# Vector-engine waits in the attention phase: score waits moved ahead of the reciprocal, and repeated mask waits replaced by a small memset

A Trainium2 kernel in raw Bass, reviewed for correctness before it was run.

## The reference

~~~python
import numpy as np
import jax
import jax.numpy as jnp
def _softmax(x, axis=-1):
    return jax.nn.softmax(x, axis=axis)
def _gelu(x):
    return jax.nn.gelu(x, approximate=True)
def _silu(x):
    return jax.nn.silu(x)
def _sigmoid(x):
    return jax.nn.sigmoid(x)
def _layernorm(x, axis=-1, eps=1e-05):
    m = jnp.mean(x, axis=axis, keepdims=True)
    v = jnp.var(x, axis=axis, keepdims=True)
    return (x - m) / jnp.sqrt(v + eps)
def _scatter_add(tgt, idx, src, axis=0):
    return tgt.at[idx].add(src)
def _segment_sum(src, seg, n):
    return jax.ops.segment_sum(src, seg, n)
kernel_name = 'mk_xattn_ffn_d1_seqx_r2_d8b2bf'
def setup_inputs(seed: int=0):
    np.random.seed(seed)
    _w = jnp.asarray
    def _rec_inputs():
        import jax
        import jax.numpy as jnp
        _rk = jax.random.key(seed)
        x = -0.0002928 + 1 * jax.random.normal(jax.random.fold_in(_rk, 1), (8, 512, 512), jnp.float32)
        _lenS = 512 - jax.random.randint(jax.random.fold_in(_rk, 7), (8,), 0, max(1, 512 // 4) + 1, jnp.int32)
        _lenS2 = 512 - jax.random.randint(jax.random.fold_in(_rk, 8), (8,), 0, max(1, 512 // 4) + 1, jnp.int32)
        _ctx_1024P = jax.random.normal(jax.random.fold_in(_rk, 11), (8, 16, 512), jnp.float32)
        _ctx_1024c = jax.random.dirichlet(jax.random.fold_in(_rk, 511), 0.3 * jnp.ones((16,), jnp.float32), (8, 512))
        _ctx_1024t = jnp.einsum('bsk,bkd->bsd', _ctx_1024c, _ctx_1024P)
        _ctx_1024t = _ctx_1024t * jax.lax.rsqrt(jnp.mean(jnp.square(_ctx_1024t)) + 1e-12) * 0.953939
        ctx_1024 = -1.39393e-06 + 0.999914 * (_ctx_1024t + 0.3 * jax.random.normal(jax.random.fold_in(_rk, 611), (8, 512, 512), jnp.float32))
        return (x, ctx_1024)
    x, ctx_1024 = _rec_inputs()
    def _L0_xattn_setup():
        import jax, jax.numpy as jnp
        import numpy as np
        D_MODEL = 512
        NUM_HEADS = 16
        D_K = D_MODEL // NUM_HEADS
        LOCAL_WINDOW = 128
        SCALE = 1.0 / np.float32(np.sqrt(D_K))
        NEG = -1000000000.0
        def _band_mask(S):
            i = jnp.arange(S)
            diff = i[None, :] - i[:, None]
            half = LOCAL_WINDOW // 2
            return (diff >= -half) & (diff < half)
        key = jax.random.key(seed)
        ks = jax.random.split(key, 11)
        B, S, D = (2, 1024, D_MODEL)
        s = 1.0 / np.float32(np.sqrt(D))
        return {'query': jax.random.normal(ks[0], (B, S, D), jnp.float32), 'key': jax.random.normal(ks[1], (B, S, D), jnp.float32), 'value': jax.random.normal(ks[2], (B, S, D), jnp.float32), 'Wq': jax.random.normal(ks[3], (D, D), jnp.float32) * s, 'bq': jnp.zeros((D,), jnp.float32), 'Wk': jax.random.normal(ks[4], (D, D), jnp.float32) * s, 'bk': jnp.zeros((D,), jnp.float32), 'Wv': jax.random.normal(ks[5], (D, D), jnp.float32) * s, 'bv': jnp.zeros((D,), jnp.float32), 'Wo': jax.random.normal(ks[6], (D, D), jnp.float32) * s, 'bo': jnp.zeros((D,), jnp.float32)}
    _L0_xattn_all = _L0_xattn_setup()
    _L0_xattn_in = {k: v for k, v in _L0_xattn_all.items() if k in ('Wq', 'bq', 'Wk', 'bk', 'Wv', 'bv', 'Wo', 'bo')}
    del _L0_xattn_all
    def _L0_ffn_setup():
        import jax, jax.numpy as jnp
        import numpy as np
        EPS = 1e-08
        def _ste(x, q):
            return x + jax.lax.stop_gradient(q - x)
        def quant_act_uint8(x):
            s = jax.lax.stop_gradient(jnp.maximum(jnp.max(x), EPS)) / 255.0
            q = jnp.clip(jnp.round(x / s), 0.0, 255.0) * s
            return (_ste(x, q), s)
        def quant_weight_int8_perchannel(w):
            s = jax.lax.stop_gradient(jnp.maximum(jnp.max(jnp.abs(w), axis=1, keepdims=True), EPS)) / 127.0
            q = jnp.clip(jnp.round(w / s), -128.0, 127.0) * s
            return (_ste(w, q), s[:, 0])
        def quant_bias_int32(b, s_in, s_w):
            s = jax.lax.stop_gradient(s_in * s_w)
            q = jnp.round(b / s) * s
            return _ste(b, q)
        def quant_linear(x, w, b):
            xq, s_in = quant_act_uint8(x)
            wq, s_w = quant_weight_int8_perchannel(w)
            bq = quant_bias_int32(b, s_in, s_w)
            return jnp.einsum('btd,fd->btf', xq, wq) + bq
        key = jax.random.key(seed)
        k1, k2, k3, k4, k5 = jax.random.split(key, 5)
        B, S, D, F = (4, 1024, 512, 2048)
        return {'x': jax.random.normal(k1, (B, S, D), dtype=jnp.float32), 'w1': jax.random.normal(k2, (F, D), dtype=jnp.float32) * (1.0 / np.sqrt(D)), 'b1': jax.random.normal(k3, (F,), dtype=jnp.float32) * 0.01, 'w2': jax.random.normal(k4, (D, F), dtype=jnp.float32) * (1.0 / np.sqrt(F)), 'b2': jax.random.normal(k5, (D,), dtype=jnp.float32) * 0.01}
    _L0_ffn_all = _L0_ffn_setup()
    _L0_ffn_in = {k: v for k, v in _L0_ffn_all.items() if k in ('w1', 'b1', 'w2', 'b2')}
    del _L0_ffn_all
    return {'x': x, 'ctx_1024': ctx_1024, 'L0_xattn_Wq': _L0_xattn_in['Wq'], 'L0_xattn_bq': _L0_xattn_in['bq'], 'L0_xattn_Wk': _L0_xattn_in['Wk'], 'L0_xattn_bk': _L0_xattn_in['bk'], 'L0_xattn_Wv': _L0_xattn_in['Wv'], 'L0_xattn_bv': _L0_xattn_in['bv'], 'L0_xattn_Wo': _L0_xattn_in['Wo'], 'L0_xattn_bo': _L0_xattn_in['bo'], 'L0_ffn_w1': _L0_ffn_in['w1'], 'L0_ffn_b1': _L0_ffn_in['b1'], 'L0_ffn_w2': _L0_ffn_in['w2'], 'L0_ffn_b2': _L0_ffn_in['b2']}
def reference(x, ctx_1024, L0_xattn_Wq, L0_xattn_bq, L0_xattn_Wk, L0_xattn_bk, L0_xattn_Wv, L0_xattn_bv, L0_xattn_Wo, L0_xattn_bo, L0_ffn_w1, L0_ffn_b1, L0_ffn_w2, L0_ffn_b2):
    import jax
    import jax.numpy as jnp
    def _L0_xattn_ref(query, key, value, Wq, bq, Wk, bk, Wv, bv, Wo, bo):
        import jax, jax.numpy as jnp
        import numpy as np
        D_MODEL = 512
        NUM_HEADS = 16
        D_K = D_MODEL // NUM_HEADS
        LOCAL_WINDOW = 128
        SCALE = 1.0 / np.float32(np.sqrt(D_K))
        NEG = -1000000000.0
        def _band_mask(S):
            i = jnp.arange(S)
            diff = i[None, :] - i[:, None]
            half = LOCAL_WINDOW // 2
            return (diff >= -half) & (diff < half)
        B, S, D = query.shape
        H, dk = (NUM_HEADS, D_K)
        def proj(x, W, b):
            return (x @ W.T + b).reshape(B, S, H, dk).transpose(0, 2, 1, 3)
        Q = proj(query, Wq, bq)
        K = proj(key, Wk, bk)
        V = proj(value, Wv, bv)
        scores = jnp.einsum('bhqd,bhkd->bhqk', Q, K) * SCALE
        band = _band_mask(S)
        scores = jnp.where(band[None, None, :, :], scores, NEG)
        attn = jax.nn.softmax(scores, axis=-1)
        out = jnp.einsum('bhqk,bhkd->bhqd', attn, V)
        out = out.transpose(0, 2, 1, 3).reshape(B, S, D)
        return out @ Wo.T + bo
    def _L0_ffn_ref(x, w1, b1, w2, b2):
        import jax, jax.numpy as jnp
        import numpy as np
        EPS = 1e-08
        def _ste(x, q):
            return x + jax.lax.stop_gradient(q - x)
        def quant_act_uint8(x):
            s = jax.lax.stop_gradient(jnp.maximum(jnp.max(x), EPS)) / 255.0
            q = jnp.clip(jnp.round(x / s), 0.0, 255.0) * s
            return (_ste(x, q), s)
        def quant_weight_int8_perchannel(w):
            s = jax.lax.stop_gradient(jnp.maximum(jnp.max(jnp.abs(w), axis=1, keepdims=True), EPS)) / 127.0
            q = jnp.clip(jnp.round(w / s), -128.0, 127.0) * s
            return (_ste(w, q), s[:, 0])
        def quant_bias_int32(b, s_in, s_w):
            s = jax.lax.stop_gradient(s_in * s_w)
            q = jnp.round(b / s) * s
            return _ste(b, q)
        def quant_linear(x, w, b):
            xq, s_in = quant_act_uint8(x)
            wq, s_w = quant_weight_int8_perchannel(w)
            bq = quant_bias_int32(b, s_in, s_w)
            return jnp.einsum('btd,fd->btf', xq, wq) + bq
        h = jax.nn.relu(quant_linear(x, w1, b1))
        return quant_linear(h, w2, b2)
    x = x + _L0_xattn_ref(_layernorm(x, axis=-1), ctx_1024, ctx_1024, L0_xattn_Wq, L0_xattn_bq, L0_xattn_Wk, L0_xattn_bk, L0_xattn_Wv, L0_xattn_bv, L0_xattn_Wo, L0_xattn_bo)
    x = x + _L0_ffn_ref(_layernorm(x, axis=-1), L0_ffn_w1, L0_ffn_b1, L0_ffn_w2, L0_ffn_b2)
    return x
_drawn_inputs = setup_inputs
def setup_inputs(seed=0):
    import zlib
    import numpy as np
    out = dict(_drawn_inputs(seed))
    spreads = {'L0_xattn_bq': (0.0, 0.355),
     'L0_xattn_bk': (0.0, 0.8),
     'L0_xattn_bv': (0.0, 0.1),
     'L0_xattn_bo': (0.0, 0.1)}
    factors = {'L0_ffn_b1': 6.137, 'L0_ffn_b2': 7.28}
    for name, (base, spread) in spreads.items():
        noise = np.random.default_rng([zlib.crc32(name.encode()), seed]).standard_normal(out[name].shape)
        drawn = base * np.exp(spread * noise) if base else spread * noise
        out[name] = jnp.asarray(drawn.astype(out[name].dtype))
    for name, factor in factors.items():
        out[name] = (out[name] * factor).astype(out[name].dtype)
    return out
~~~

## The kernel before

This version passed the check below.

Parts that the change does not touch are left out, as marked.

~~~python
import math
from contextlib import ExitStack
import concourse.bass as bass
from concourse import mybir
ALU = mybir.AluOpType
ACT = mybir.ActivationFunctionType
AX = mybir.AxisListType
F32, F32R, BF16 = mybir.dt.float32, mybir.dt.float32r, mybir.dt.bfloat16
I32, U8, I8 = mybir.dt.int32, mybir.dt.uint8, mybir.dt.int8
BYTES = {F32: 4, F32R: 4, I32: 4, BF16: 2, U8: 1, I8: 1}
P = 128
HALF = 64
HEADS = 16
LN_EPS = 1e-5
Q_EPS = 1e-8
NEG = -1e30
LARGE = 3e38
class Count:
    def __init__(self, sem):
        self.sem, self.before, self.inside, self.turns = sem, 0, 0, 0
    def loop(self, i, each):
        self.before, self.inside, self.turns, self.each = self.before + self.inside, 0, i * each, each
    def end(self, trips):
        assert self.inside == self.each, (self.inside, self.each)
        self.before, self.inside, self.turns = self.before + self.each * trips, 0, 0
    def link(self, eng, instruction):
        instruction.then_inc(self.sem, 1)
        self.inside += 1
        eng.wait_ge(self.sem, self.turns + (self.before + self.inside))
def build(nc, x, ctx_in, wq, bq, wk, bk, wv, bv, wo, bo, w1, b1, w2, b2, out):
    B, S, D = x.shape
    F = w1.shape[0]
    DK = D // HEADS
    KT = D // P
    HG = P // DK
    TT = S // P
    FT = F // P
    NT = B * TT
    UN = KT * TT
    SCALE = 1.0 / math.sqrt(DK)
    assert (S, D, HG, TT) == (512, 512, 4, 4) and S % 512 == 0
    before_loop = ([("Wk", k) for k in range(KT)] + [("Wq", k) for k in range(KT)]
                   + [("C", t) for t in range(TT)] + [("X", t) for t in range(TT)]
                   + [("K", 0), ("Q", 0)] + [("Wv", k) for k in range(KT)]
                   + [("V", t) for t in range(TT)] + [("Wo", k) for k in range(KT)])
    fill = {0: [("K", 1)], 1: [("Q", 1)], 4: [("K", 2)], 5: [("Q", 2)], 8: [("K", 3)], 9: [("Q", 3)]}
    fill_next = {10: [("C", 0), ("C", 1)], 11: [("X", 0), ("X", 1)], 12: [("C", 2), ("C", 3)],
                 13: [("X", 2), ("X", 3)], 14: [("K", 0)], 15: [("Q", 0)]}
    vs, os_ = [("V", t) for t in range(TT)], [("O", t) for t in range(TT)]
    def slot_uses(u, last):
        return fill.get(u, []) + ([] if last else fill_next.get(u, []))
    def loop_uses(last):
        return [use for u in range(UN) for use in slot_uses(u, last)] + ([] if last else vs) + os_
    EACH = len(loop_uses(False))
    EACH_HI = EACH - TT
    BEFORE = len(before_loop)
    assert EACH % 2 == 0 and BEFORE % 2 == 0
    LAST_DONE = (B - 1) * EACH + BEFORE + len(loop_uses(True))
    def use_number(b, use, last=False):
        return b * EACH + (BEFORE + loop_uses(last).index(use))
    def hi_number(b, use, last=False):
        return b * EACH_HI + (BEFORE + loop_uses(last).index(use))
    with ExitStack() as stack:
        def sem(name):
            return stack.enter_context(nc.semaphore(name))
        start = (nc.sbuf_base + 31) // 32 * 32
        at = [start]
        def sb(name, shape, dt, where=None):
            size = (math.prod(shape[1:]) * BYTES[dt] + 31) // 32 * 32
            here = at[0] if where is None else where
            if where is None:
                at[0] += size
            return nc.alloc_sbuf_tensor_at(name, shape, dt, offset=here)
        ident = sb("ident", [P, P], F32)
        ident_b = sb("ident_b", [P, P], BF16)
        x1_mean_var = sb("x1_mean_var", [P, NT, 2], F32)
        x1_max = sb("x1_max", [P, NT], F32)
        phase = at[0]
        bq_c, bk_c, bv_c = (sb(n, [P, KT], F32) for n in ("bq_c", "bk_c", "bv_c"))
        bo_row = sb("bo_row", [P, D], F32)
        mask = sb("mask", [P, 2, 2 * P], BF16)
        weights = at[0]
        W = {n: [sb(f"W{n}T_{part}", [P, KT, D], F32R) for part in ("hi", "lo")] for n in "qkvo"}
        xT = [sb(f"xT_{part}", [P, KT, S], F32R) for part in ("hi", "lo")]
        cT = [sb(f"cT_{part}", [P, KT, S], F32R) for part in ("hi", "lo")]
        qT = [sb(f"qT_{part}", [P, 2, S], F32R) for part in ("hi", "lo")]
        kB = [[sb(f"kB{r}_{part}", [P, HG, S], F32R) for part in ("hi", "lo")] for r in range(2)]
        vN = [sb(f"v_{part}", [P, TT, D], F32R) for part in ("hi", "lo")]
        probs_at = at[0]
        probs = sb("probs", [P, 2, HG, 2 * P], F32)
        turned_at = at[0]
        pT = [sb(f"pT_{part}", [P, 2, HG * P], F32R) for part in ("hi", "lo")]
        attn_at = at[0]
        aT = [sb(f"aT_{part}", [P, KT, S], F32R) for part in ("hi", "lo")]
        x_nat = sb("x_nat", [P, TT, D], F32)
        c_nat = sb("c_nat", [P, 2, D], F32)
        res = sb("res", [P, 2, D], F32)
        neg_max = sb("neg_max", [P, 2, HG], F32)
        row_sum = sb("row_sum", [P, 2, HG], F32)
        recip = sb("recip", [P, P], F32)
        recipT = sb("recipT", [P, P], F32)
        attn = sb("attn", [P, P], F32)
        stats6 = sb("stats6", [P, TT, 6], F32)
        mean_var = sb("mean_var", [P, TT, 2], F32)
        rs_v = sb("rs_v", [P, TT], F32)
        rs_y = sb("rs_y", [P, TT], I32)
        rs_t = sb("rs_t", [P, TT], F32)
        res_stats = sb("res_stats", [P, TT, 6], F32)
        res_mv = sb("res_mv", [P, TT, 2], F32)
        res_max = sb("res_max", [P, TT], F32)
        w_nat = {n: sb(f"w_nat_{n}", [P, KT, D], F32, where)
                 for n, where in (("k", probs_at), ("q", attn_at), ("v", attn_at + KT * D * 4), ("o", turned_at))}
        at[0] = phase
        w1T = sb("w1T", [P, KT, F], BF16)
        w2T = sb("w2T", [P, FT, D], BF16)
        xqT = sb("xqT", [P, KT, B * S], BF16)
        hq_at = at[0]
        hq = [sb(f"hq{r}", [P, FT, S], BF16) for r in range(2)]
        w1_nat = sb("w1_nat", [P, FT, D], F32, hq_at)
        w2_nat = sb("w2_nat", [P, KT, F], F32)
        w8 = sb("w8", [P, 2, D], I8)
        wb = sb("wb", [P, 2, D], BF16)
        h8 = sb("h8", [P, 4, S], U8)
        x1_in = sb("x1_in", [P, 4, D], F32)
        xq8 = sb("xq8", [P, 2, D], U8)
        xqb = sb("xqb", [P, 2, D], BF16)
        x1_res = sb("x1_res", [P, 2, TT, D], F32)
        scaled = sb("scaled", [P, 2, D], F32)
        y_out = sb("y_out", [P, 2, D], F32)
        scale2_row = sb("scale2_row", [P, D], F32)
        b2_row = sb("b2_row", [P, D], F32)
        rnd_a = sb("rnd_a", [P, D], F32)
        rnd_b = sb("rnd_b", [P, D], F32)
        rnd_c = sb("rnd_c", [P, D], F32)
        s_w2_wide = sb("s_w2_wide", [P, KT, P], F32)
        b1_c = sb("b1_c", [P, FT], F32)
        sc = sb("sc", [P, 16], F32)
        g_xmax, g_xall, s_in, inv_in, g_hmax, g_hall, s_h, inv_h = (sc[:, i:i + 1] for i in range(8))
        n_v = sb("n_v", [P, NT], F32)
        n_y = sb("n_y", [P, NT], I32)
        n_t = sb("n_t", [P, NT], F32)
        n_a = sb("n_a", [P, NT], F32)
        am1, s_w1, inv_w1 = (sb(n, [P, FT], F32) for n in ("am1", "s_w1", "inv_w1"))
        am2, s_w2, inv_w2 = (sb(n, [P, KT], F32) for n in ("am2", "s_w2", "inv_w2"))
        acc_max = sb("acc_max", [P, FT, B], F32)
        acc_top, s1, b1q, h_scale, h_bias = (sb(n, [P, FT], F32) for n in ("acc_top", "s1", "b1q", "h_scale", "h_bias"))
        banks = stack.enter_context(nc.psum_tensor("banks", [P, 8, 512], F32))
        score_bank = [banks[:, i, :] for i in (0, 1)]
        turn_bank = [banks[:, i, :] for i in (2, 3)]
        value_bank = banks[:, 4, :]
        recip_bank = banks[:, 5, 0:P]
        work_bank = [banks[:, i, :] for i in (6, 7)]
        x1_dram = nc.dram_tensor("x1_rows", (NT, P, D), F32, kind="Internal").ap()
        w_in = {n: sem(f"w_in_{n}") for n in "qkvo"}
        small_in = sem("small_in")
        x_in = sem("x_in")
        c_in = [sem("c_in0"), sem("c_in1")]
        res_in = [sem("res_in0"), sem("res_in1")]
        x1_out = [sem("x1_out0"), sem("x1_out1")]
        ident_zero = sem("ident_zero")
        ident_ready = sem("ident_ready")
        mask_ready = sem("mask_ready")
        x_normed = sem("x_normed")
        work_ready = sem("work_ready")
        work_hi = sem("work_hi")
        work_done = sem("work_done")
        scores_ready = sem("scores_ready")
        masked = sem("masked")
        probs_ready = sem("probs_ready")
        turned_ready = sem("turned_ready")
        pT_hi = sem("pT_hi")
        pT_lo = sem("pT_lo")
# ... lines 173 to 209 left out
        def _(sp):
            def load_wrapping(dst, b, signal):
                sp.dma_start(dst[0:HALF], x_rows(b, S - HALF, HALF)).then_inc(signal, 16)
                sp.dma_start(dst[HALF:P], x_rows(b, 0, HALF)).then_inc(signal, 16)
            def x_rows(b, first, n):
                return x[bass.ds(b, 1), first:first + n, :].rearrange("b r d -> (b r) d")
            def c_rows(b, t):
                return ctx_in[bass.ds(b, 1), t * P:(t + 1) * P, :].rearrange("b r d -> (b r) d")
            def load_x(b):
                load_wrapping(x_nat[:, 0, :], b, x_in)
# ... lines 220 to 247 left out
            def batch(b, last):
                if not last:
                    sp.wait_ge(work_ready, b * EACH + BEFORE)
                    load_x(b + 1)
                    load_c(b + 1, 0)
                    load_c(b + 1, 1)
                for t in (0, 1):
                    sp.wait_ge(x1_out[t], b * 32)
                    load_res(b, t)
                if not last:
                    for t in (2, 3):
                        sp.wait_ge(work_ready, use_number(b, ("C", t - 2)) + 1)
# ... lines 260 to 314 left out
        def _(pool):
# ... lines 316 to 328 left out
            pool.affine_select(out=mask[:, 1, :], in_=mask[:, 1, :], compare_op=ALU.is_gt, fill=NEG,
                               base=P, pattern=[[-1, 2 * P]], channel_multiplier=1).then_inc(mask_ready, 1)
            pool.wait_ge(small_in, 64)
            def batch(b):
# ... lines 333 to 353 left out
        def _(pe):
# ... lines 355 to 362 left out
            def pair(two, *index):
                return tuple(part[index] for part in two)
            every = slice(None)
            def cut(i, n=P):
                return slice(i * n, (i + 1) * n)
            def work(use, number, parity, b, seen):
                kind, i = use
                bank = work_bank[parity]
                if not (isinstance(number, int) and number < 2):
                    pe.wait_ge(work_done, number - 1)
                if kind[0] == "W":
# ... lines 374 to 401 left out
            def scores(b, u, seen):
                c, j = divmod(u, TT)
                seen([("K", c), ("Q", c)])
                for half in range(2):
                    if not (isinstance(b, int) and b == 0 and u == 0):
                        pe.wait_ge(masked, b * 2 * UN + (2 * (u - 1) + half + 1))
                    bank = score_bank[half][:, :].rearrange("p (h k) -> p h k", h=2)
                    n = 0
                    for qp, kp in ((0, 0), (0, 1), (1, 0)):
                        k = kB[c % 2][kp][:, 2 * half:2 * half + 2, :]
                        if j == 0:
                            k = k.rearrange("p h (a n) -> p h a n", a=TT)[:, :, 0:TT:TT - 1, :]
                            o = score_bank[half][:, :].rearrange("p (h a k) -> p h a k", h=2, a=2)
                        else:
                            k, o = k[:, :, (j - 1) * P:(j + 1) * P], bank
                        mm = pe.matmul(o, qT[qp][:, c % 2, cut(j)], k, start=(n == 0), stop=(n == 2))
                        n += 1
                    mm.then_inc(scores_ready, 1)
            def turn_probs(b, u):
                pe.wait_ge(probs_ready, b * UN + (u + 1))
                for i in range(2):
                    pe.wait_ge(pT_lo, b * 2 * UN + max(0, 2 * (u - 1) + i + 1))
                    for h in range(HG):
                        tr = pe.transpose(turn_bank[i][:, cut(h)], probs[:, u % 2, h, cut(i)], ident[:, :])
                    tr.then_inc(turned_ready, 1)
            def values(b, u, seen):
                c, j = divmod(u, TT)
                tiles = (0, TT - 1) if j == 0 else (j - 1, j)
                seen([("V", TT - 1)])
                if not (isinstance(b, int) and b == 0 and u == 0):
                    pe.wait_ge(values_taken, b * UN + u)
                pe.wait_ge(pT_lo, b * 2 * UN + (2 * u + 2))
                three(value_bank, lambda i: pair(vN, every, tiles[i], cut(c)),
                      lambda i: pair(pT, every, i, every), range(2), values_ready)
            def turn_recip(b, u):
                pe.wait_ge(recip_ready, b * UN + (u + 1))
                if not (isinstance(b, int) and b == 0 and u == 0):
                    pe.wait_ge(recipT_taken, b * UN + u)
                pe.transpose(recip_bank, recip[:, :], ident[:, :]).then_inc(recipT_ready, 1)
# ... lines 441 to 447 left out
            def batch(b, last):
                mine = loop_uses(last)
                parity = {use: n % 2 for n, use in enumerate(mine)}
                def seen_at(position):
                    def seen(uses):
# ... lines 453 to 455 left out
                        else:
                            pe.wait_ge(work_done, b * EACH + BEFORE)
                    return seen
                at_use = 0
                for u in range(UN):
# ... lines 461 to 470 left out
                values(b, UN - 1, seen_at(0))
                if not last:
                    for use in vs[:2]:
                        work(use, use_number(b, use), parity[use], b + 1, seen_at(at_use))
# ... lines 475 to 485 left out
            def turn_tile(src, number, parity):
                bank = work_bank[parity].bitcast(BF16)
                pe.wait_ge(int_bf16, number + 1)
                if not (isinstance(number, int) and number < 2):
                    pe.wait_ge(int_placed, number - 1)
                for k in range(4):
# ... lines 492 to 498 left out
            def first_product_max(n, last):
                pe.wait_ge(int_placed, n * TT + (FT + TT))
                for f in range(FT):
                    if not (isinstance(n, int) and n == 0 and f < 4):
                        pe.wait_ge(acc1_taken, n * FT + (f - 3))
                    for k in range(KT):
                        mm = pe.matmul(banks[:, f % 4, :], w1T[:, k, cut(f)], xqT[:, k, bass.ds(n * S, S)],
                                       start=(k == 0), stop=(k == KT - 1))
                    mm.then_inc(acc1_ready, 1)
                    if f % 4 == 3 and not last:
                        t = f // 4
                        turn_tile(xqb, n * TT + (FT + TT + t), t % 2)
# ... lines 511 to 514 left out
            INTS = FT + NT
# ... lines 516 to 523 left out
            def hidden(n):
                for f in range(FT):
                    if not (isinstance(n, int) and n == 0 and f < 4):
                        pe.wait_ge(h8_ready, n * FT + (f - 3))
                    for k in range(KT):
# ... lines 529 to 531 left out
            def outputs(n, r):
                pe.wait_ge(hq_ready, n * FT + FT)
                for t in range(TT):
                    if not (isinstance(n, int) and n == 0 and t < 2):
                        pe.wait_ge(sum_taken, n * TT + (t - 1))
                    for f in range(FT):
# ... lines 538 to 550 left out
        def _(act):
            def hi_part(dst, src, bias=None):
                return act.activation(dst, src, ACT.Identity, bias=0.0 if bias is None else bias)
            def place_of(use, two):
                kind, i = use
                return {"X": xT, "C": cT}[kind][two][:, :, i * P:(i + 1) * P]
            def take_hi(use, number_hi, number, parity):
                kind, i = use
# ... lines 559 to 580 left out
            def turned_hi(b, u):
                if not (isinstance(b, int) and b == 0 and u == 0):
                    act.wait_ge(values_ready, b * UN + u)
                for i in range(2):
                    act.wait_ge(turned_ready, b * 2 * UN + (2 * u + i + 1))
                    hi_part(pT[0][:, i, :], turn_bank[i]).then_inc(pT_hi, 1)
            def recip_copy(b, u):
                act.wait_ge(recipT_ready, b * UN + (u + 1))
                if not (isinstance(b, int) and b == 0 and u == 0):
                    act.wait_ge(values_taken, b * UN + u)
                act.copy(recipT[:, :], recip_bank).then_inc(recipT_taken, 1)
            def attn_high(b, u):
                c, j = divmod(u, TT)
                act.wait_ge(values_taken, b * UN + (u + 1))
                hi_part(aT[0][:, c, j * P:(j + 1) * P], attn[:, :], bv_c[:, c:c + 1]).then_inc(attn_hi, 1)
            act.wait_ge(small_in, 64)
            for n, use in enumerate(before_loop):
                take_hi(use, n, n, n % 2)
                if use == ("V", TT - 1):
                    exps(0, 0)
            def batch(b, last):
                mine = loop_uses(last)
                for u in range(UN):
                    turned_hi(b, u)
                    if u > 0:
                        attn_high(b, u - 1)
                    if u + 1 < UN:
                        exps(b, u + 1)
                    for use in slot_uses(u, last):
                        take_hi(use, hi_number(b, use, last), use_number(b, use, last), mine.index(use) % 2)
                    recip_copy(b, u)
                attn_high(b, UN - 1)
                if not last:
                    for use in vs:
                        take_hi(use, hi_number(b, use), use_number(b, use), mine.index(use) % 2)
                    exps(b + 1, 0)
            with act.Fori(0, B - 1) as b:
                batch(b, False)
            batch(B - 1, True)
            def to_bf16(dst, src, number, parity):
                act.wait_ge(int8_ready, number + 1)
                if not (isinstance(number, int) and number < 2):
                    act.wait_ge(int_turned, number - 1)
                act.copy(dst[:, parity, :], src[:, parity, :]).then_inc(int_bf16, 1)
            for m in range(FT):
                to_bf16(wb, w8, m, m % 2)
            for t in range(TT):
                to_bf16(xqb, xq8, FT + t, t % 2)
            with act.Fori(0, B - 1) as n:
                for t in range(TT):
                    to_bf16(xqb, xq8, n * TT + (FT + TT + t), t % 2)
            for m in range(KT * FT // 4):
                to_bf16(wb, w8, FT + NT + m, m % 2)
            act.wait_ge(rows_ready, 1)
            def hidden_all(n):
                for f in range(FT):
                    act.wait_ge(acc2_ready, n * FT + (f + 1))
                    if not (isinstance(n, int) and n == 0 and f < 4):
                        act.wait_ge(hq_ready, n * FT + (f - 3))
                    act.activation(h8[:, f % 4, :], banks[:, f % 4, :], ACT.Relu, bias=h_bias[:, f:f + 1],
                                   scale=h_scale[:, f:f + 1]).then_inc(h8_ready, 1)
            hidden_all(0)
            with act.Fori(1, B) as n:
                hidden_all(n)
        @block.vector
        def _(dve):
            own = Count(dve_own)
            def link(instruction):
                own.link(dve, instruction)
            def constants_stand():
                dve.wait_ge(mask_ready, 1)
            def as_f32(ap):
                return ap.bitcast(F32)
            def lo_part(dst, src, hi, bias=None):
                if bias is None:
                    return dve.tensor_tensor(dst, src, as_f32(hi), ALU.subtract)
                return dve.scalar_tensor_tensor(out=dst, in0=src, scalar=bias, in1=as_f32(hi),
                                                op0=ALU.add, op1=ALU.subtract)
            def inverse_root(v, y, t):
                yf = y.bitcast(F32)
                link(dve.tensor_scalar(y, v.bitcast(I32), -0.5, 1597463007.0, ALU.mult, ALU.add))
                for _ in range(4):
                    link(dve.scalar_tensor_tensor(out=t, in0=yf, scalar=-0.5, in1=yf, op0=ALU.mult, op1=ALU.mult))
                    link(dve.tensor_tensor(t, t, v, ALU.mult))
                    link(dve.scalar_tensor_tensor(out=yf, in0=t, scalar=1.5, in1=yf, op0=ALU.add, op1=ALU.mult))
            def x_stats(b):
                dve.wait_ge(x_in, b * 48 + 48)
                for t in range(TT):
                    last = dve.bn_stats(stats6[:, t, :], x_nat[:, t, :])
                link(last)
                for t in range(TT):
                    constants_stand()
                    last = dve.bn_aggr(mean_var[:, t, :], stats6[:, t, :])
                link(last)
                link(dve.tensor_scalar(rs_v[:, :], mean_var[:, :, 1], LN_EPS, None, ALU.add))
            def x_norm(b):
                for t in range(TT):
                    last = dve.tensor_scalar(x_nat[:, t, :], x_nat[:, t, :], mean_var[:, t, 0:1],
                                             rs_y[:, t:t + 1].bitcast(F32), ALU.subtract, ALU.mult)
                last.then_inc(x_normed, 1)
            def take_lo(use, number_hi, number, parity, b):
                kind, i = use
                bank = work_bank[parity]
                if kind != "O":
                    dve.wait_ge(work_hi, number_hi + 1)
                if kind[0] == "W":
                    lo_part(W[kind[1]][1][:, i, :], bank, W[kind[1]][0][:, i, :]).then_inc(work_done, 1)
                elif kind in "CX":
                    two = {"X": xT, "C": cT}[kind]
                    cols = slice(i * P, (i + 1) * P)
                    lo_part(two[1][:, :, cols], bank.rearrange("p (k n) -> p k n", k=KT), two[0][:, :, cols]
                            ).then_inc(work_done, 1)
                elif kind == "Q":
                    lo_part(qT[1][:, i % 2, :], bank, qT[0][:, i % 2, :], bq_c[:, i:i + 1]).then_inc(work_done, 1)
                elif kind == "K":
                    for h in range(HG):
                        r = slice(h * DK, (h + 1) * DK)
                        last = lo_part(kB[i % 2][1][r, h, :], bank[r, :], kB[i % 2][0][r, h, :], bk_c[r, i:i + 1])
                    last.then_inc(work_done, 1)
                elif kind == "V":
                    lo_part(vN[1][:, i, :], bank, vN[0][:, i, :]).then_inc(work_done, 1)
                else:
                    dve.wait_ge(work_ready, number + 1)
                    dve.wait_ge(res_biased, b * TT + (i + 1))
                    constants_stand()
                    dve.tensor_tensor_reduce(res[:, i % 2, :], bank, res[:, i % 2, :], 1.0, -LARGE, ALU.add, ALU.max,
                                             res_max[:, i:i + 1]).then_inc(work_done, 1)
                    dve.wait_ge(work_done, number + 1)
                    link(dve.bn_stats(res_stats[:, i, :], res[:, i % 2, :]))
                    constants_stand()
                    dve.bn_aggr(res_mv[:, i, :], res_stats[:, i, :]).then_inc(x1_ready, 1)
            def mask_scores(b, u):
                r, m = u % 2, (0 if u % TT == 0 else 1)
                if not (isinstance(b, int) and b == 0 and u < 2):
                    dve.wait_ge(turned_ready, b * 2 * UN + 2 * (u - 1))
                for half in range(2):
                    dve.wait_ge(scores_ready, b * 2 * UN + (2 * u + half + 1))
                    constants_stand()
                    for h in range(2):
                        hh = 2 * half + h
                        last = dve.tensor_tensor_reduce(probs[:, r, hh, :], score_bank[half][:, h * 2 * P:(h + 1) * 2 * P],
                                                        mask[:, m, :], -SCALE, LARGE, ALU.add, ALU.min,
                                                        neg_max[:, r, hh:hh + 1])
                    last.then_inc(masked, 1)
            def reciprocal(b, u):
                dve.wait_ge(probs_ready, b * UN + (u + 1))
                if not (isinstance(b, int) and b == 0 and u == 0):
                    dve.wait_ge(recipT_ready, b * UN + u)
                dve.reciprocal(recip[:, :].rearrange("p (h d) -> p h d", h=HG),
                               row_sum[:, u % 2, :].unsqueeze(2).to_broadcast([P, HG, DK])).then_inc(recip_ready, 1)
            def turned_low(b, u):
                for i in range(2):
                    dve.wait_ge(pT_hi, b * 2 * UN + (2 * u + i + 1))
                    lo_part(pT[1][:, i, :], turn_bank[i], pT[0][:, i, :]).then_inc(pT_lo, 1)
            def take_values(b, u):
                dve.wait_ge(values_ready, b * UN + (u + 1))
                dve.wait_ge(recipT_taken, b * UN + (u + 1))
                if not (isinstance(b, int) and b == 0 and u == 0):
                    dve.wait_ge(attn_hi, b * UN + u)
                    dve.wait_ge(attn_lo, b * UN + u)
                for h in range(HG):
                    r = slice(h * DK, (h + 1) * DK)
                    last = dve.tensor_tensor(attn[r, :], value_bank[r, h * P:(h + 1) * P], recipT[r, :], ALU.mult)
                last.then_inc(values_taken, 1)
            def attn_low(b, u):
                c, j = divmod(u, TT)
                cols = slice(j * P, (j + 1) * P)
                dve.wait_ge(attn_hi, b * UN + (u + 1))
                lo_part(aT[1][:, c, cols], attn[:, :], aT[0][:, c, cols], bv_c[:, c:c + 1]).then_inc(attn_lo, 1)
            for r in range(2):
                for part in range(2):
                    last = dve.memset(as_f32(kB[r][part][:, :, :]), 0.0)
            link(last)
            x_stats(0)
            inverse_root(rs_v[:, :], rs_y[:, :], rs_t[:, :])
            x_norm(0)
            dve.wait_ge(mask_ready, 1)
            dve.wait_ge(small_in, 64)
            for n, use in enumerate(before_loop):
                take_lo(use, n, n, n % 2, 0)
                if use == ("V", TT - 1):
                    mask_scores(0, 0)
            def batch(b, last):
                mine = loop_uses(last)
                for u in range(UN):
                    reciprocal(b, u)
                    if u + 1 < UN:
                        mask_scores(b, u + 1)
                    if u > 0:
                        take_values(b, u - 1)
                    turned_low(b, u)
                    if u > 0:
                        attn_low(b, u - 1)
                    if not last:
                        if u == 4:
                            x_stats(b + 1)
                        if u == 5:
                            inverse_root(rs_v[:, :], rs_y[:, :], rs_t[:, :])
                        if u == 7:
                            x_norm(b + 1)
                    for use in slot_uses(u, last):
                        take_lo(use, hi_number(b, use, last), use_number(b, use, last), mine.index(use) % 2, b)
                take_values(b, UN - 1)
                attn_low(b, UN - 1)
                if not last:
                    for use in vs:
                        take_lo(use, hi_number(b, use), use_number(b, use), mine.index(use) % 2, b)
                    mask_scores(b + 1, 0)
                for use in os_:
                    take_lo(use, None, use_number(b, use, last), mine.index(use) % 2, b)
                dve.wait_ge(x1_ready, b * TT + TT)
                dve.tensor_copy(x1_max[:, bass.ds(b * TT, TT)], res_max[:, :])
                link(dve.tensor_copy(x1_mean_var[:, bass.ds(b * TT, TT), :], res_mv[:, :, :]))
            with dve.Fori(0, B - 1) as b:
                own.loop(b, 3 + 13 + TT + 1)
                batch(b, False)
                own.end(B - 1)
            batch(B - 1, True)
            link(dve.tensor_scalar(n_v[:, :], x1_mean_var[:, :, 1], LN_EPS, None, ALU.add))
            inverse_root(n_v[:, :], n_y[:, :], n_t[:, :])
            n_r = n_y[:, :].bitcast(F32)
            link(dve.tensor_tensor(n_t[:, :], x1_max[:, :], x1_mean_var[:, :, 0], ALU.subtract))
            link(dve.tensor_tensor(n_t[:, :], n_t[:, :], n_r, ALU.mult))
            dve.tensor_reduce(g_xmax, n_t[:, :], AX.X, ALU.max).then_inc(xmax_ready, 1)
            for m in range(FT):
                if m % 4 == 0:
                    dve.wait_ge(w1_in, 64)
                last = dve.tensor_reduce(am1[:, m:m + 1], w1_nat[:, m, :], AX.X, ALU.max, apply_absolute_value=True)
            link(last)
            link(dve.tensor_scalar(s_w1[:, :], am1[:, :], Q_EPS, 1.0 / 127.0, ALU.max, ALU.mult))
            link(dve.reciprocal(inv_w1[:, :], s_w1[:, :]))
            def round_ints(dst, src, number, parity, *how):
                if not (isinstance(number, int) and number < 2):
                    dve.wait_ge(int_bf16, number - 1)
                dve.tensor_scalar(dst[:, parity, :], src, *how).then_inc(int8_ready, 1)
            def place_ints(dst, number, parity):
                dve.wait_ge(int_turned, number + 1)
                dve.tensor_copy(dst, work_bank[parity].bitcast(BF16)[:, 0:4 * P].rearrange("p (k n) -> p k n", k=4)
                                ).then_inc(int_placed, 1)
            def w1_place(m):
                place_ints(w1T[:, :, m * P:(m + 1) * P], m, m % 2)
            for m in range(FT):
                round_ints(w8, w1_nat[:, m, :], m, m % 2, inv_w1[:, m:m + 1], None, ALU.mult)
                if m > 0:
                    w1_place(m - 1)
            w1_place(FT - 1)
            dve.wait_ge(xmax_all, 1)
            link(dve.tensor_scalar(s_in, g_xall, Q_EPS, 1.0 / 255.0, ALU.max, ALU.mult))
            link(dve.reciprocal(inv_in, s_in))
            link(dve.tensor_scalar(n_a[:, :], n_r, inv_in, None, ALU.mult))
            def x_round(i, t):
                dve.wait_ge(x1_back[t], i * 16 + 16)
                col = i * TT + t
                round_ints(xq8, x1_in[:, t, :], i * TT + (FT + t), t % 2, x1_mean_var[:, bass.ds(col, 1), 0],
                           n_a[:, bass.ds(col, 1)], ALU.subtract, ALU.mult)
            def x_place(i, t):
                place_ints(xqT[:, :, bass.ds(i * S + t * P, P)], i * TT + (FT + t), t % 2)
            for t in range(TT):
                x_round(0, t)
                x_place(0, t)
            def first_max(n, last):
                for f in range(FT):
                    if f % 4 == 0 and not last:
                        x_round(n + 1, f // 4)
                    dve.wait_ge(acc1_ready, n * FT + (f + 1))
                    dve.tensor_reduce(acc_max[:, f, bass.ds(n, 1)], banks[:, f % 4, :], AX.X, ALU.max
                                      ).then_inc(acc1_taken, 1)
                    if f % 4 == 3 and not last:
                        x_place(n + 1, f // 4)
            with dve.Fori(0, B - 1) as n:
# ... lines 851 to 878 left out
            INTS = FT + NT
# ... lines 880 to 897 left out
            def hidden(n, r):
                for f in range(FT):
                    dve.wait_ge(h8_ready, n * FT + (f + 1))
                    if f == 0 and not (isinstance(n, int) and n < 2):
                        dve.wait_ge(sum_ready, (n - 1) * TT)
                    dve.tensor_copy(hq[r][:, f, :], h8[:, f % 4, :]).then_inc(hq_ready, 1)
# ... lines 904 to 925 left out
INPUTS = ["x", "ctx_1024", "L0_xattn_Wq", "L0_xattn_bq", "L0_xattn_Wk", "L0_xattn_bk", "L0_xattn_Wv", "L0_xattn_bv",
          "L0_xattn_Wo", "L0_xattn_bo", "L0_ffn_w1", "L0_ffn_b1", "L0_ffn_w2", "L0_ffn_b2"]
def kernel(**inputs):
# ... lines 929 to 933 left out
    for name in INPUTS:
        a = np.ascontiguousarray(inputs[name])
        arrays[f"in_{name}"] = a
        args.append(nc.dram_tensor(f"in_{name}", a.shape, mybir.dt.from_np(a.dtype), kind="ExternalInput").ap())
    args.append(nc.dram_tensor("out_0", inputs["x"].shape, F32, kind="ExternalOutput").ap())
    build(nc, *args)
    r = run_bass_kernel_spmd(nc, [arrays], core_ids=[0])
    return r.results[0]["out_0"]
~~~

## The change

The Vector engine waited on `mask_ready` again before every half of `mask_scores`, every O tile's `tensor_tensor_reduce` and every `bn_aggr`, although the mask is built only once. The change drops those repeated waits. It gathers the score waits of a unit into `wait_for_scores`, issued ahead of `reciprocal`, so that the four masking instructions follow with no wait between them. Where a wait must still stand directly before such an instruction, a one-column memset into `spare` takes it, and `Count.link` is split so that signalling and waiting can be used separately.

~~~diff
--- before.py
+++ after.py
@@ -23,11 +23,13 @@
     def end(self, trips):
         assert self.inside == self.each, (self.inside, self.each)
         self.before, self.inside, self.turns = self.before + self.each * trips, 0, 0
     def link(self, eng, instruction):
+        eng.wait_ge(*self.signal(instruction))
+    def signal(self, instruction):
         instruction.then_inc(self.sem, 1)
         self.inside += 1
-        eng.wait_ge(self.sem, self.turns + (self.before + self.inside))
+        return self.sem, self.turns + (self.before + self.inside)
 def build(nc, x, ctx_in, wq, bq, wk, bk, wv, bv, wo, bo, w1, b1, w2, b2, out):
     B, S, D = x.shape
     F = w1.shape[0]
     DK = D // HEADS
@@ -104,8 +106,9 @@
         mean_var = sb("mean_var", [P, TT, 2], F32)
         rs_v = sb("rs_v", [P, TT], F32)
         rs_y = sb("rs_y", [P, TT], I32)
         rs_t = sb("rs_t", [P, TT], F32)
+        spare = sb("spare", [P, 1], F32)
         res_stats = sb("res_stats", [P, TT, 6], F32)
         res_mv = sb("res_mv", [P, TT, 2], F32)
         res_max = sb("res_max", [P, TT], F32)
         w_nat = {n: sb(f"w_nat_{n}", [P, KT, D], F32, where)
@@ -646,10 +649,10 @@
         def _(dve):
             own = Count(dve_own)
             def link(instruction):
                 own.link(dve, instruction)
-            def constants_stand():
-                dve.wait_ge(mask_ready, 1)
+            def carry_waits():
+                dve.memset(spare[:, 0:1], 0.0)
             def as_f32(ap):
                 return ap.bitcast(F32)
             def lo_part(dst, src, hi, bias=None):
                 if bias is None:
@@ -667,10 +670,10 @@
                 dve.wait_ge(x_in, b * 48 + 48)
                 for t in range(TT):
                     last = dve.bn_stats(stats6[:, t, :], x_nat[:, t, :])
                 link(last)
+                carry_waits()
                 for t in range(TT):
-                    constants_stand()
                     last = dve.bn_aggr(mean_var[:, t, :], stats6[:, t, :])
                 link(last)
                 link(dve.tensor_scalar(rs_v[:, :], mean_var[:, :, 1], LN_EPS, None, ALU.add))
             def x_norm(b):
@@ -701,22 +704,22 @@
                     lo_part(vN[1][:, i, :], bank, vN[0][:, i, :]).then_inc(work_done, 1)
                 else:
                     dve.wait_ge(work_ready, number + 1)
                     dve.wait_ge(res_biased, b * TT + (i + 1))
-                    constants_stand()
+                    carry_waits()
                     dve.tensor_tensor_reduce(res[:, i % 2, :], bank, res[:, i % 2, :], 1.0, -LARGE, ALU.add, ALU.max,
                                              res_max[:, i:i + 1]).then_inc(work_done, 1)
                     dve.wait_ge(work_done, number + 1)
                     link(dve.bn_stats(res_stats[:, i, :], res[:, i % 2, :]))
-                    constants_stand()
+                    carry_waits()
                     dve.bn_aggr(res_mv[:, i, :], res_stats[:, i, :]).then_inc(x1_ready, 1)
+            def wait_for_scores(b, u):
+                if not (isinstance(b, int) and b == 0 and u < 2):
+                    dve.wait_ge(turned_ready, b * 2 * UN + 2 * (u - 1))
+                dve.wait_ge(scores_ready, b * 2 * UN + (2 * u + 2))
             def mask_scores(b, u):
                 r, m = u % 2, (0 if u % TT == 0 else 1)
-                if not (isinstance(b, int) and b == 0 and u < 2):
-                    dve.wait_ge(turned_ready, b * 2 * UN + 2 * (u - 1))
                 for half in range(2):
-                    dve.wait_ge(scores_ready, b * 2 * UN + (2 * u + half + 1))
-                    constants_stand()
                     for h in range(2):
                         hh = 2 * half + h
                         last = dve.tensor_tensor_reduce(probs[:, r, hh, :], score_bank[half][:, h * 2 * P:(h + 1) * 2 * P],
                                                         mask[:, m, :], -SCALE, LARGE, ALU.add, ALU.min,
@@ -758,12 +761,15 @@
             dve.wait_ge(small_in, 64)
             for n, use in enumerate(before_loop):
                 take_lo(use, n, n, n % 2, 0)
                 if use == ("V", TT - 1):
+                    wait_for_scores(0, 0)
                     mask_scores(0, 0)
             def batch(b, last):
                 mine = loop_uses(last)
                 for u in range(UN):
+                    if u + 1 < UN:
+                        wait_for_scores(b, u + 1)
                     reciprocal(b, u)
                     if u + 1 < UN:
                         mask_scores(b, u + 1)
                     if u > 0:
@@ -784,8 +790,10 @@
                 attn_low(b, UN - 1)
                 if not last:
                     for use in vs:
                         take_lo(use, hi_number(b, use), use_number(b, use), mine.index(use) % 2, b)
+                    wait_for_scores(b + 1, 0)
+                    carry_waits()
                     mask_scores(b + 1, 0)
                 for use in os_:
                     take_lo(use, None, use_number(b, use, last), mine.index(use) % 2, b)
                 dve.wait_ge(x1_ready, b * TT + TT)
~~~

## The check

The check is the build for the chip, then a run in the instruction-level simulator with its race detector on. The run must end, and the outputs must be finite and agree with the reference within bounds. The ways it can end:

A. it passes
B. a data race: two accesses to the same memory (SBUF, PSUM or DRAM) that nothing orders, a PSUM bank conflict among them
C. a semaphore race: a wait that different increments can meet, or an increment or clear that is not ordered with a wait and can change what the wait sees
D. deadlock or hang: instructions wait on each other for ever, whether the build finds the cycle, the simulator stops, or the run times out
E. NaN or inf turns up in an output or on the way
F. wrong values: finite, but they differ from the reference by more than the check allows
G. a read of memory that was never written or still holds another tile's data, or an access out of bounds
H. the build refuses the kernel: no space, an operand or instruction that the hardware rules do not allow, or a check of the builder such as low-precision accumulation
I. the chip stops the program with an error

## The review, before the run

**Moved score waits (deadlock).** `wait_for_scores(b, u + 1)` now precedes `reciprocal(b, u)`.
- It needs `scores(b, u+1)` and `turn_probs(b, u-1)` from the PE.
- Apart from the `work_done` wait for K and Q, both halves of those scores wait only on `masked` up to `2*u + half + 1`, which are the increments of `mask_scores(b, u)`, one DVE turn earlier. Waiting for both halves at once therefore closes no cycle.
- K and Q for the next c are placed in slots 0/1, 4/5 and 8/9, well before units 4, 8 and 12.
- A cycle would need `turn_recip(b, u)` ahead of `scores(b, u+1)` in the PE stream. Those lines are not shown, but ACT's `recip_copy(b, u)` ends its unit, so the PE transpose most likely does too.

**Semaphore counts.** `scores_ready` still rises by 2 per unit, and the single wait `b*2*UN + 2*u + 2` covers both halves. `link` still adds one increment and one wait. The memsets signal nothing, so `own.loop(b, 3 + 13 + TT + 1)` stays exact.

**Mask.** The `dve.wait_ge(mask_ready, 1)` before the `before_loop` pass remains and covers every later read. `x_stats(0)` never needed the mask.

**Waits carried by the memset.** The DVE queue is in order. Once the memset has taken the `own`, `res_biased` or `scores_ready` wait, the following `bn_aggr` or `tensor_tensor_reduce` is behind it. `mask_scores(0, 0)` has no memset, but its one wait has a constant threshold, as the old mask wait had.

**Space.** `spare` adds 32 bytes. Phase one comes to about 211,136 bytes plus the base, under the roughly 212,992 usable. Phase two ends well below the address of `spare`, so nothing overlays it.

**`spare` itself.** This place deserves the least trust. Every `carry_waits()` writes the same column with `dve.memset(spare[:, 0:1], 0.0)`, without an increment. Two such writes are ordered by semaphore only if the DVE waits on the completion of something issued at or after the first.
- Inside one O tile this holds. The first memset precedes the reduce, and `dve.wait_ge(work_done, number + 1)` waits for that reduce.
- In `x_stats` the `link(last)` after `bn_aggr` does the same.
- Between O tiles it does not. Tile 0 ends with memset, then `bn_aggr(...).then_inc(x1_ready, 1)`, with no wait on `x1_ready`. Tile 1 waits on `work_ready` and `res_biased`, then writes `spare` again.
- The PE's work for O1 waits for `work_done >= number - 1`, which reaches back only to V3 or, in the last batch, to the use two places before. The residual bias for tile 1 has no evident dependence on tile 0's `bn_aggr`. Neither path carries the completion of tile 0's second memset.
- The memset before `mask_scores(b + 1, 0)` and the first one of O0 are a second such pair. `masked` is not waited on by the DVE, and O0 needs only V2 and the attention tiles.

These are write-after-write pairs on one engine. The values are equal and nobody reads them, so the numbers cannot suffer; the question is what the detector accepts. The code treats program order as insufficient. Dependent DVE operations are linked, and `take_values` waits on the DVE's own `attn_lo` before overwriting `attn`, a same-engine write-after-read. The Trainium skill (VectorE: DVE Perf Modes) says the drain between operations is no data-visibility fence for a same-engine read-after-write. A detector that applies the same rule to any overlapping pair reports `spare`. One that exempts in-order writes by one engine lets it pass, and then nothing else here fails.

**Numerics and uninitialised reads.** The arithmetic is unchanged, and `spare` is never read.

Chances: A 0.38, B 0.47, C 0.02, D 0.06, E 0.01, F 0.01, G 0.01, H 0.03, I 0.01.

Forecast: B.

## The result

The version failed with a data race.

~~~text
RaceCondition: Single-core race (core 0)
WRITE(spare_96) without proper synchronization with prior op WRITE(spare_96) which is DVE instruction #380, but this WRITE is only synchronized with DVE instructions through #378.
Prior Instruction I-5545 : DVE Memset wait:S[scores_ready]>=R[DVE_tmp_5542] out=[dt.float32@spare_96_set:[[1, 128], [1, 1]]] mode=Const constant=0 
Current Instruction I-5560 : DVE Memset wait:S[res_biased]>=R[DVE_tmp_5557] out=[dt.float32@spare_96_set:[[1, 128], [1, 1]]] mode=Const constant=0 
~~~

## The repair

A later version passed the same check. Against the failing version:

~~~diff
--- before.py
+++ after.py
@@ -101,19 +101,19 @@
         row_sum = sb("row_sum", [P, 2, HG], F32)
         recip = sb("recip", [P, P], F32)
         recipT = sb("recipT", [P, P], F32)
         attn = sb("attn", [P, P], F32)
         stats6 = sb("stats6", [P, TT, 6], F32)
         mean_var = sb("mean_var", [P, TT, 2], F32)
         rs_v = sb("rs_v", [P, TT], F32)
         rs_y = sb("rs_y", [P, TT], I32)
         rs_t = sb("rs_t", [P, TT], F32)
-        spare = sb("spare", [P, 1], F32)
+        spare = sb("spare", [P, 2 + 2 * TT], F32)
         res_stats = sb("res_stats", [P, TT, 6], F32)
         res_mv = sb("res_mv", [P, TT, 2], F32)
         res_max = sb("res_max", [P, TT], F32)
         w_nat = {n: sb(f"w_nat_{n}", [P, KT, D], F32, where)
                  for n, where in (("k", probs_at), ("q", attn_at), ("v", attn_at + KT * D * 4), ("o", turned_at))}
         at[0] = phase
         w1T = sb("w1T", [P, KT, F], BF16)
         w2T = sb("w2T", [P, FT, D], BF16)
         xqT = sb("xqT", [P, KT, B * S], BF16)
@@ -644,20 +644,20 @@
                                    scale=h_scale[:, f:f + 1]).then_inc(h8_ready, 1)
             hidden_all(0)
             with act.Fori(1, B) as n:
                 hidden_all(n)
         @block.vector
         def _(dve):
             own = Count(dve_own)
             def link(instruction):
                 own.link(dve, instruction)
-            def carry_waits():
-                dve.memset(spare[:, 0:1], 0.0)
+            def carry_waits(site):
+                dve.memset(spare[:, site:site + 1], 0.0)
             def as_f32(ap):
                 return ap.bitcast(F32)
             def lo_part(dst, src, hi, bias=None):
                 if bias is None:
                     return dve.tensor_tensor(dst, src, as_f32(hi), ALU.subtract)
                 return dve.scalar_tensor_tensor(out=dst, in0=src, scalar=bias, in1=as_f32(hi),
                                                 op0=ALU.add, op1=ALU.subtract)
             def inverse_root(v, y, t):
                 yf = y.bitcast(F32)
@@ -665,19 +665,19 @@
                 for _ in range(4):
                     link(dve.scalar_tensor_tensor(out=t, in0=yf, scalar=-0.5, in1=yf, op0=ALU.mult, op1=ALU.mult))
                     link(dve.tensor_tensor(t, t, v, ALU.mult))
                     link(dve.scalar_tensor_tensor(out=yf, in0=t, scalar=1.5, in1=yf, op0=ALU.add, op1=ALU.mult))
             def x_stats(b):
                 dve.wait_ge(x_in, b * 48 + 48)
                 for t in range(TT):
                     last = dve.bn_stats(stats6[:, t, :], x_nat[:, t, :])
                 link(last)
-                carry_waits()
+                carry_waits(0)
                 for t in range(TT):
                     last = dve.bn_aggr(mean_var[:, t, :], stats6[:, t, :])
                 link(last)
                 link(dve.tensor_scalar(rs_v[:, :], mean_var[:, :, 1], LN_EPS, None, ALU.add))
             def x_norm(b):
                 for t in range(TT):
                     last = dve.tensor_scalar(x_nat[:, t, :], x_nat[:, t, :], mean_var[:, t, 0:1],
                                              rs_y[:, t:t + 1].bitcast(F32), ALU.subtract, ALU.mult)
                 last.then_inc(x_normed, 1)
@@ -699,24 +699,24 @@
                     for h in range(HG):
                         r = slice(h * DK, (h + 1) * DK)
                         last = lo_part(kB[i % 2][1][r, h, :], bank[r, :], kB[i % 2][0][r, h, :], bk_c[r, i:i + 1])
                     last.then_inc(work_done, 1)
                 elif kind == "V":
                     lo_part(vN[1][:, i, :], bank, vN[0][:, i, :]).then_inc(work_done, 1)
                 else:
                     dve.wait_ge(work_ready, number + 1)
                     dve.wait_ge(res_biased, b * TT + (i + 1))
-                    carry_waits()
+                    carry_waits(2 + 2 * i)
                     dve.tensor_tensor_reduce(res[:, i % 2, :], bank, res[:, i % 2, :], 1.0, -LARGE, ALU.add, ALU.max,
                                              res_max[:, i:i + 1]).then_inc(work_done, 1)
                     dve.wait_ge(work_done, number + 1)
                     link(dve.bn_stats(res_stats[:, i, :], res[:, i % 2, :]))
-                    carry_waits()
+                    carry_waits(3 + 2 * i)
                     dve.bn_aggr(res_mv[:, i, :], res_stats[:, i, :]).then_inc(x1_ready, 1)
             def wait_for_scores(b, u):
                 if not (isinstance(b, int) and b == 0 and u < 2):
                     dve.wait_ge(turned_ready, b * 2 * UN + 2 * (u - 1))
                 dve.wait_ge(scores_ready, b * 2 * UN + (2 * u + 2))
             def mask_scores(b, u):
                 r, m = u % 2, (0 if u % TT == 0 else 1)
                 for half in range(2):
                     for h in range(2):
@@ -786,19 +786,19 @@
                             x_norm(b + 1)
                     for use in slot_uses(u, last):
                         take_lo(use, hi_number(b, use, last), use_number(b, use, last), mine.index(use) % 2, b)
                 take_values(b, UN - 1)
                 attn_low(b, UN - 1)
                 if not last:
                     for use in vs:
                         take_lo(use, hi_number(b, use), use_number(b, use), mine.index(use) % 2, b)
                     wait_for_scores(b + 1, 0)
-                    carry_waits()
+                    carry_waits(1)
                     mask_scores(b + 1, 0)
                 for use in os_:
                     take_lo(use, None, use_number(b, use, last), mine.index(use) % 2, b)
                 dve.wait_ge(x1_ready, b * TT + TT)
                 dve.tensor_copy(x1_max[:, bass.ds(b * TT, TT)], res_max[:, :])
                 link(dve.tensor_copy(x1_mean_var[:, bass.ds(b * TT, TT), :], res_mv[:, :, :]))
             with dve.Fori(0, B - 1) as b:
                 own.loop(b, 3 + 13 + TT + 1)
                 batch(b, False)
~~~

## Which parts matter

Each of these was run through the same check:

- only the part of the repair at lines 110 to 110 (from `spare = sb("spare", [P, 1], F32)`) of the failing version: failed with a data race, as before
- the repair without its part at lines 110 to 110 (from `spare = sb("spare", [P, 1], F32)`) of the failing version: was refused by the build ("IndexError: slice (Some(1), Some(2), None) for dimension 1 is out of range [0, 1] for [128, 1] /   line 648, in build: @block.vector /   line 804, in _: batch(b, False)")

## Why

**The fault.** Every call of `carry_waits()` runs `dve.memset(spare[:, 0:1], 0.0)`. All the sites therefore write one column, and the memset carries no increment of its own. The waits it replaced, `dve.wait_ge(mask_ready, 1)`, wrote no memory and could not collide.

**Which two writes.** The prior operation is a memset that waits on `scores_ready`. That is the one between `wait_for_scores(b + 1, 0)` and `mask_scores(b + 1, 0)`. The current one waits on `res_biased`, so it is the first memset of an O tile. It must belong to O0: a later tile comes after O0's `dve.wait_ge(work_done, number + 1)`, which waits for a reduce that follows the prior memset.

**The numbers.**
- Before the loop the Vector engine runs 4 memsets of `kB`, 10 instructions in `x_stats(0)`, 13 in `inverse_root`, 4 in `x_norm`, 33 for `before_loop` and 4 in `mask_scores(0, 0)`: 68 in all.
- The first trip, up to and including the four V tiles, adds 247. The memset is then the 316th.
- 64 of those instructions are `tensor_tensor_reduce` with an accumulator output. The Trainium skill (VectorE: DVE Perf Modes) counts such an operation as two instructions. With that, the memset is #380, the number in the message, in the first trip of the loop.
- V3 is then #379 and V2 is #378.

**Why only through #378.** O0's memset follows `dve.wait_ge(work_ready, number + 1)`. The PE's work for O0 had waited for `pe.wait_ge(work_done, number - 1)`. With O0 as use N, that covers uses up to N-2, which is V2. Neither `res_biased` nor any other wait brought a later Vector completion. The Vector engine waits on no signal from the masking instructions (`masked` goes to the PE), so nothing proves #380 complete when `spare` is written again. The detector does not count issue order between these two Vector instructions as ordering.

**The repair.** Each site gets its own column: 0 for `x_stats`, 1 before `mask_scores(b + 1, 0)`, and 2 to 9 for the two memsets of each O tile. Two different sites no longer share bytes. What remains is one site against itself a trip later, and waits already in the code order that:
- column 0 by `link(last)` after `bn_aggr`;
- columns 1, 2, 4, 6 and 8 by `dve.wait_ge(work_done, number + 1)`, since the reduce it waits for comes after the memset;
- columns 3, 5, 7 and 9 by `dve.wait_ge(x1_ready, b * TT + TT)` at the end of the batch.

**What the part runs decide.** Widening `spare` alone left the race. The site numbers without the wider tensor failed with an `IndexError` at build. Both parts are needed: the separate columns remove the overlap, and the width only gives them room. The moved score waits were kept, and the repaired version passed with them.

**Cure or silence.** The overlapping writes of different sites are gone, and a site's own next write is ordered by the waits above, so the race itself is removed, not hidden. No value was ever at stake, because every write stores 0.0 and no printed line reads `spare`.

**Not settled.** The run stopped at the first report. Whether O0's second memset against O1's first would have been reported next is not shown. Those two also used column 0, with no wait on `x1_ready` between them; the repair separates them too. A completion increment on each memset, waited for before the next one, would also order the writes; not run.

## On a chip

No harm to the results is to be expected on a chip: both writes store 0.0 in the same column and no printed line reads `spare`, so either order leaves the same bytes. This rests on the code alone; no chip run is shown.

## The review in hindsight

The review forecast the right letter and named the right buffer. The step that decided it was to ask, for each neighbouring pair of `carry_waits()` calls, which completion the Vector engine had waited for in between, instead of relying on its in-order queue. It then saw from `take_values` that this kernel orders even same-engine accesses by semaphore.

The pair that the tool reported is the one the review listed second: "The memset before `mask_scores(b + 1, 0)` and the first one of O0 are a second such pair." Its reason, "O0 needs only V2 and the attention tiles", is the edge that the message gives as #378. The pair listed first, between O tiles, comes later in the batch, so the run stopped before reaching it.

The main thing left open about the race was whether the detector exempts in-order writes by one engine. The kernel's own habit of linking Vector operations was the evidence against that, and the review used it.

## What to carry to other kernels

A dummy memset that is added only to carry a wait still writes memory, and that write needs ordering like any other. When several sites share a scratch cell, take each neighbouring pair of writes and find the wait between them that proves the first complete; issue order on one engine did not satisfy the detector here, even for equal values that nobody reads. Giving each site its own cell still leaves each site against its own next write, and that pair needs a wait between the two as well.
